# A change to a kernel

A Trainium2 kernel in raw Bass. Each change is traced through the code before it is run; then its result is given, and at the end why.

## The inputs

From the reference program:

~~~python
kernel_name = 'mk_flamingo_gated_d2_seqx_r4_b6da94'
~~~

The reference program's inputs, by name, type and shape:

~~~text
x: float32 [4, 512, 512]
ctx_2048: float32 [4, 512, 512]
mask_BxSxS2_ff0: float32 [4, 512, 512]
g_xattn: float32 [2]
g_ffn: float32 [2]
L0_ffn_w_r: float32 [512]
L0_ffn_b_r: float32 []
L0_ffn_w1: float32 [512, 2048]
L0_ffn_b1: float32 [2048]
L0_ffn_w2: float32 [2048, 512]
L0_ffn_b2: float32 [512]
L1_xattn_wq: float32 [512, 512]
L1_xattn_bq: float32 [512]
L1_xattn_wk: float32 [512, 512]
L1_xattn_bk: float32 [512]
L1_xattn_wv: float32 [512, 512]
L1_xattn_bv: float32 [512]
L1_xattn_wo: float32 [512, 512]
L1_xattn_bo: float32 [512]
L1_ffn_W1: float32 [2048, 512]
L1_ffn_W2: float32 [512, 2048]
~~~

## The kernel

This version passes the check below. Parts that the changes do not touch are left out, as marked.

~~~python
from contextlib import ExitStack
import concourse.bass as bass
from concourse import mybir
F32 = mybir.dt.float32
BF16 = mybir.dt.bfloat16
I32 = mybir.dt.int32
I16 = mybir.dt.int16
F32R = mybir.dt.float32r
FP8 = mybir.dt.float8e4
ALU = mybir.AluOpType
ACT = mybir.ActivationFunctionType
AX = mybir.AxisListType
P = 128
# ... lines 14 to 65 left out
):
    with ExitStack() as ctx:
        sh = Shared()
        C = x.shape[2]
# ... lines 70 to 78 left out
        sh.psum = [ctx.enter_context(nc.psum_tensor(f"psum{i}", [P, 512], F32)) for i in range(8)]
# ... lines 80 to 91 left out
def layer0(nc, sh, x, ctx_in, g_xattn, g_ffn, w_r, b_r, w1, b1, w2, b2, wq, wk, wv, wo, bw1, bw2):
    B, S, C = x.shape
    DF = w1.shape[1]
    T = S // P
# ... lines 96 to 102 left out
    ident, ident_b, ones, gates, psum, psum_b = sh.ident, sh.ident_b, sh.ones, sh.gates, sh.psum, sh.psum_b
    gate_x0, gate_f0 = gates[:, 0:1], gates[:, 2:3]
    with ExitStack() as ctx:
# ... lines 106 to 130 left out
        earlier = sb("earlier", [P, T, S], BF16)
# ... lines 132 to 257 left out
        with nc.Block() as block:
# ... lines 259 to 363 left out
            def _(act):
# ... lines 365 to 376 left out
                def sigmoid(b, n):
# ... lines 378 to 380 left out
                    act.copy(sig_hi[:, n, :], sig[:, n, :]).then_inc(sig_hi_ready, 1)
                def spread_scores(b, bank):
                    act.wait_ge(score_psum, b + 1)
                    act.copy(score_row[min(b, 1)][:, :], bank[:, :]).then_inc(score_row_ready, 1)
                def cross_attend(b, more):
                    sigmoid(b, 0)
                    for c in range(CT_):
                        act.wait_ge(ctxT_psum, b * CT_ + c + 1)
                        act.copy(ctxT_hi[:, c, :], psum[4 + c][:, :]).then_inc(ctxT_hi_ready, 1)
# ... lines 390 to 393 left out
                    if more:
                        centred_highs(b + 1)
                        context_highs(b + 1)
                    for k in range(b, CT_ if b == B - 2 else min(b + 1, B - 2)):
                        act.wait_ge(w1_loaded, k * 16 + 16)
                        act.copy(w1_hi[:, k, :], w1_raw[:, k, :]).then_inc(w1_hi_ready, 1)
# ... lines 400 to 408 left out
                def selected_highs(b):
                    for i in range(2):
                        act.wait_ge(xsel_psum, 2 * b + i + 1)
                        act.copy(xselT_hi[b % 2][:, 2 * i:2 * i + 2, :], sel_bank(2 * b + i)[:, :]).then_inc(xsel_hi_ready, 1)
# ... lines 413 to 441 left out
                def weights(slot):
# ... lines 443 to 455 left out
                    if 1 <= m <= 8:
                        if second:
                            turned_chunk(m - 1, 1)
                        elif m == 8:
# ... lines 460 to 486 left out
            def _(pe):
# ... lines 488 to 492 left out
                def cross_attend(b, more):
# ... lines 494 to 603 left out
            def _(dve):
# ... lines 605 to 668 left out
                def cross_attend(b, more):
                    if more:
# ... lines 671 to 682 left out
                    if more:
# ... lines 684 to 688 left out
                    if more:
# ... lines 690 to 697 left out
                    if more:
# ... lines 699 to 730 left out
                def feed_forward(b, more):
                    if more:
# ... lines 733 to 774 left out
def layer1(nc, sh, ctx_in, mask, bq, bk, bv, bo, out):
    B, S, C = ctx_in.shape
    DF = sh.bw1T.shape[2]
    T = S // P
# ... lines 779 to 781 left out
    HEADS = 16
    HD = C // HEADS
    HPG = P // HD
    GROUPS = HEADS // HPG
    UNITS = GROUPS * HPG * T
    Q_SCALE = float(HD) ** -0.5
    ident, ident_b, ones, psum, psum_b, psum_i = sh.ident, sh.ident_b, sh.ones, sh.psum, sh.psum_b, sh.psum_i
    gate_x1, gate_f1 = sh.gates[:, 1:2], sh.gates[:, 3:4]
    with ExitStack() as ctx:
# ... lines 791 to 803 left out
        attnT = sb("attnT", [P, 2, 256])
# ... lines 805 to 836 left out
        held = sb("held", [P, 16])
# ... lines 838 to 848 left out
        neg_max = sb("neg_max", [P, UNITS])
# ... lines 850 to 855 left out
        probsT = at("probsT", [P, 2, HPG, T, 2 * P], F32, arena)
# ... lines 857 to 879 left out
        wv_in, wq_in, wo_in, wk_in = [at(f"w_in2{i}", [P, CT_, C], F32, q4_at + 8 * K * i) for i in range(4)]
        w_whole = at("w_whole2", [P, 2, CT_, C], BF16, q4_at + 40 * K)
        bias_cols_loaded = sem("bias_cols_loaded")
        bias_rows_loaded = sem("bias_rows_loaded")
        bq_ready = sem("bq_ready")
        chain1 = sem("chain1")
        linear_psum = sem("linear_psum")
        linear_act_ready = sem("linear_act_ready")
        linear_dve_ready = sem("linear_dve_ready")
        x_loaded = sem("x_loaded2")
        c_loaded = sem("c_loaded2")
        m_loaded = sem("m_loaded")
        chain2 = sem("chain2")
        ctxT_psum = sem("ctxT_psum2")
        ctxT_ready = sem("ctxT_ready2")
        k_psum = sem("k_psum")
        k_hi_ready = sem("k_hi_ready")
        k_lo_ready = sem("k_lo_ready")
        k_stacked = sem("k_stacked")
        first_k_stacked = sem("first_k_stacked")
        first_q_stacked = [sem("first_q_stacked_0"), sem("first_q_stacked_1")]
        v_psum = sem("v_psum")
        v_ready = sem("v_ready")
        qx_ready = sem("qx_ready")
        sx_ready = sem("sx_ready")
        sxrow_psum = sem("sxrow_psum")
        sxrow_ready = sem("sxrow_ready")
        qxT_psum = sem("qxT_psum")
        qxT_ready = sem("qxT_ready")
        q_psum = sem("q_psum")
        q_scaled = sem("q_scaled")
        q_hi_ready = sem("q_hi_ready")
        q_lo_ready = sem("q_lo_ready")
        q_stacked = [sem("q_stacked_0"), sem("q_stacked_1")]
        x_used = sem("x_used")
        rstd_q_ready = sem("rstd_q_ready")
        xnq_ready = sem("xnq_ready")
        inv_q_ready = sem("inv_q_ready")
        xnq_rounding = sem("xnq_rounding")
        out_scaled = sem("out_scaled")
        x3_ready = sem("x3_ready")
        score_psum = sem("score_psum2")
        masked_ready = sem("masked_ready")
        probs_ready = sem("probs_ready")
        pT_psum = sem("pT_psum")
        pT_ready = [sem("pT_ready_even"), sem("pT_ready_odd")]
        av_psum = sem("av_psum")
        av_ready = sem("av_ready")
        o_psum = sem("o_psum")
        o_ready = sem("o_ready")
        out_psum = sem("out_psum")
        h_psum = sem("h_psum2")
        h_ready = sem("h_ready2")
        hq_ready = sem("hq_ready")
        hqT_psum = sem("hqT_psum")
        hqT_act_ready = sem("hqT_act_ready")
        hqT_dve_ready = sem("hqT_dve_ready")
        h_inv_ready = sem("h_inv_ready")
        h_rounding = sem("h_rounding")
# ... lines 939 to 954 stand in the diff
            hg, i = divmod(s - LAG - UH - delay - UH + 1, UH)
            return hg if 0 <= hg < HG and i == 0 else None
        def unit(u):
            hg, i = divmod(u, UH)
            return hg, i // 2, 2 * (hg % 2) + i % 2
        LN_LINKS = 2 * T + 3 + 3 * NEWTON_STEPS
        FIRST_LINKS = LN_LINKS + T + 3
        Q_LINKS = LN_LINKS + 2
        CHAIN2 = Q_LINKS + HG + 3 + 1 + LN_LINKS + T + 4 + 4 * T + FQ - 1
        def layer_norm(dve, link, src):
            layer_norm_stats(dve, link, src, stats)
            layer_norm_root(dve, link, stats, mv, var, rstd, nr_a, nr_b)
        with nc.Block() as block:
            @block.gpsimd
            def _(pool):
                def batch(b):
                    for t in range(T):
                        pool.wait_ge(out_scaled, b * T + t + 1)
                        pool.tensor_tensor(xres[:, t, :], xres[:, t, :], xn[:, t, :], ALU.add).then_inc(x3_ready, 1)
                for c, stacked in enumerate(first_q_stacked):
                    pool.wait_ge(q_hi_ready, c + 1)
                    pool.wait_ge(q_lo_ready, c + 1)
                    for g, part in enumerate((q_hi0, q_hi0, q_lo0, q_lo0)):
                        for r in range(HPG):
                            pool.dma_start(q4[HD * g:HD * (g + 1), c * HPG + r, :].bitcast(F32),
                                           part[c][HD * r:HD * (r + 1), :].bitcast(F32)).then_inc(stacked, 16)
                for b in range(B):
                    batch(b)
            @block.sync
            def _(sp):
                def load_context(b, c_in):
                    sp.dma_start(c_in[:, :, :], rows(ctx_in, b)).then_inc(c_loaded, 16)
                def stack_keys(b):
                    sp.wait_ge(k_hi_ready, b * CT_ + CT_)
                    sp.wait_ge(k_lo_ready, b * CT_ + CT_)
                    for g, part in enumerate((k_hi, k_lo, k_hi, k_lo)):
                        for r in range(HPG):
                            sp.dma_start(k4[HD * g:HD * (g + 1), r::HPG, :].bitcast(F32),
                                         part[HD * r:HD * (r + 1), :, :].bitcast(F32)).then_inc(k_stacked, 16)
                def stack_queries(b, q_hi, q_lo):
                    for half in range(2):
                        sp.wait_ge(q_hi_ready, b * CT_ + 2 * half + 2)
                        sp.wait_ge(q_lo_ready, b * CT_ + 2 * half + 2)
                        for g, part in enumerate((q_hi, q_hi, q_lo, q_lo)):
                            for r in range(HPG):
                                heads = slice(2 * half * HPG + r, 2 * (half + 1) * HPG, HPG)
                                sp.dma_start(q4[HD * g:HD * (g + 1), heads, :].bitcast(F32),
                                             part[HD * r:HD * (r + 1), 2 * half:2 * half + 2, :].bitcast(F32)
                                             ).then_inc(q_stacked[half], 16)
                load_context(0, c_in0)
                sp.wait_ge(sh.x2_stored[0], 32)
                sp.dma_start(x_in[:, :, :], tiles(sh.x_mid[0])).then_inc(x_loaded, 16)
                sp.dma_start(bq_col[:, :], bq.rearrange("(c p) -> p c", p=P),
                             allow_slow_non_contiguous=True).then_inc(bias_cols_loaded, 16)
                sp.dma_start(bk_col[:, :], bk.rearrange("(c p) -> p c", p=P),
                             allow_slow_non_contiguous=True).then_inc(bias_cols_loaded, 16)
                sp.dma_start(bv_row[:, :], bv.partition_broadcast(P)).then_inc(bias_rows_loaded, 16)
                sp.dma_start(bo_row[:, :], bo.partition_broadcast(P)).then_inc(bias_rows_loaded, 16)
                for stored in sh.x2_stored:
# ... lines 1014 to 1017 left out
                for g, part in enumerate((k_hi0, k_lo0, k_hi0, k_lo0)):
                    for r in range(HPG):
                        sp.dma_start(k4[HD * g:HD * (g + 1), r, :].bitcast(F32),
                                     part[0][HD * r:HD * (r + 1), :].bitcast(F32)).then_inc(first_k_stacked, 16)
                sp.wait_ge(k_hi_ready, CT_)
                sp.wait_ge(k_lo_ready, CT_)
                for g, part in enumerate((k_hi_rest, k_lo_rest, k_hi_rest, k_lo_rest)):
                    for r in range(HPG):
                        sp.dma_start(k4[HD * g:HD * (g + 1), HPG + r::HPG, :].bitcast(F32),
                                     part[HD * r:HD * (r + 1), :, :].bitcast(F32)).then_inc(k_stacked, 16)
# ... lines 1028 to 1030 left out
                for g, part in enumerate((q_hi_last, q_hi_last, q_lo_rest, q_lo_rest)):
                    for r in range(HPG):
                        sp.dma_start(q4[HD * g:HD * (g + 1), 2 * HPG + r::HPG, :].bitcast(F32),
                                     part[HD * r:HD * (r + 1), :, :].bitcast(F32)).then_inc(q_stacked[1], 16)
                for b in range(B - 1):
                    sp.wait_ge(x_used, b * T + T)
                    load_context(b + 1, c_in)
                    sp.wait_ge(ctxT_psum, (b + 2) * CT_)
                    sp.dma_start(x_in[:, :, :], tiles(sh.x_mid[b + 1])).then_inc(x_loaded, 16)
                    stack_keys(b + 1)
                    stack_queries(b + 1, q_hi, q_lo)
                    for half in range(2):
                        sp.wait_ge(q_stacked[half], (b + 1 + half) * 16 * STACKS)
                    sp.dma_start(m_in[:, :, :], rows(mask, b + 1)).then_inc(m_loaded, 16)
                    sp.wait_ge(x_done, b * T + T + 1)
                    sp.dma_start(rows(out, b), xres[:, :, :]).then_inc(out_stored, 16)
                sp.wait_ge(x_done, B * T + 1)
                sp.dma_start(rows(out, B - 1), xres[:, :, :]).then_inc(out_stored, 16)
                sp.wait_ge(out_stored, 16 * B + 1)
            @block.scalar
            def _(act):
                for c in range(CT_):
                    act.wait_ge(linear_psum, c + 1)
                    act.copy(wqT[:, c, :], psum_b[c][:, 0:C]).then_inc(linear_act_ready, 1)
                for c in range(CT_):
                    act.wait_ge(linear_psum, 2 * CT_ + c + 1)
                    act.copy(wkT[:, c, :], psum[c][:, :]).then_inc(linear_act_ready, 1)
                act.wait_ge(linear_psum, 4 * CT_ + 1)
                act.copy(swo_row[:, :], psum[0][:, :]).then_inc(linear_act_ready, 1)
                def turned_context(b):
                    for c in range(CT_):
                        act.wait_ge(ctxT_psum, b * CT_ + c + 1)
                        act.copy(ctxT[:, c, :], psum[CONTEXT_BANKS[c]][:, :]).then_inc(ctxT_ready, 1)
                def key_highs(b, tiles, k_hi=by_tile(k_hi)):
                    for c in tiles:
                        act.wait_ge(k_psum, b * CT_ + c + 1)
                        act.activation(k_hi[c], psum[4 + c][:, :], ACT.Identity,
                                       bias=bk_col[:, c:c + 1]).then_inc(k_hi_ready, 1)
                def turned_rows(n, qxT=qxT):
                    for i in range(2):
                        act.wait_ge(qxT_psum, 2 * n + i + 1)
                        act.activation(qxT[:, 2 * i:2 * i + 2, :], psum_i[i][:, :], ACT.Identity,
                                       bias=low_col[:, 0:1]).then_inc(qxT_ready, 1)
                def query_scales(b):
                    act.wait_ge(sxrow_psum, b + 1)
                    act.copy(sx_row[:, :], psum[3][:, :]).then_inc(sxrow_ready, 1)
                def normed_queries(b):
                    act.wait_ge(rstd_q_ready, b + 1)
                    for t in range(T):
                        act.activation(xnq[:, t, :], x_in[:, t, :], ACT.Identity, scale=rstd_q[:, t:t + 1],
                                       bias=shift_q[:, t:t + 1]).then_inc(xnq_ready, 1)
                def rounded_queries(b):
                    act.wait_ge(inv_q_ready, b + 1)
                    for t in range(T):
                        act.activation(xnq[:, t, :], xnq[:, t, :], ACT.Identity, scale=inv_q[:, t:t + 1],
                                       bias=turn_col[:, 0:1]).then_inc(xnq_rounding, 1)
                def query_highs(b, q_hi):
                    for c in range(CT_):
                        act.wait_ge(q_scaled, b * CT_ + c + 1)
                        act.activation(q_hi[c], xn[:, c, :], ACT.Identity,
# ... lines 1091 to 1097 stand in the diff
                            hg, r, nt = unit(u)
                            if hg == 1:
                                act.wait_ge(k_stacked, b * 16 * STACKS + 16 * STACKS)
                                act.wait_ge(q_stacked[1], b * 16 * STACKS + 16 * STACKS)
                            if hg >= 2:
                                act.wait_ge(av_psum, b * HG + hg - 1)
                            act.wait_ge(pT_psum, b * UNITS + u + 1)
                            act.copy(probsT[:, (hg + 1) % 2, r, :, (nt % 2) * P:(nt % 2) * P + P],
                                     turn_bank(u)[:, :].rearrange("p (l n) -> p l n", l=T)).then_inc(pT_ready[1], 1)
                        if s < UNITS:
                            u = s
                            hg, r, nt = unit(u)
                            h = (hg // 2) * HPG + r
                            act.wait_ge(masked_ready, b * UNITS + u + 1)
                            if u >= 4:
                                act.wait_ge(pT_psum, b * UNITS + u - 3)
# ... lines 1114 to 1123 stand in the diff
                        if t == 3 and f == 0:
                            act.wait_ge(hqT_psum, b * T * 2 + 2)
                        act.activation(hact[:, t % 3, 512 * f:512 * f + 512], psum[2 + f][:, :], ACT.Silu,
                                       scale=h_unit[:, t:t + 1]).then_inc(h_ready, 1)
                def round_hidden(b, t):
                    act.wait_ge(h_inv_ready, b + 1)
                    act.activation(hact[:, t % 3, :], hact[:, t % 3, :], ACT.Identity, scale=h_inv[:, t:t + 1],
                                   bias=turn_col[:, 0:1]).then_inc(h_rounding, 1)
                def hidden_turned(b, t, banks):
                    for i in banks:
                        act.wait_ge(hqT_psum, (b * T + t) * 2 + i + 1)
                        act.activation(hqT[:, t % 2, 8 * i:8 * i + 8, :], psum_i[i][:, :], ACT.Identity,
                                       bias=low_col[:, 0:1]).then_inc(hqT_act_ready, 1)
                def batch(b, more):
                    attend(b, more)
                    if more:
                        key_highs(b + 1, range(2))
                    turned_rows(3 * b + 1)
                    if more:
                        normed_queries(b)
                        key_highs(b + 1, range(2, CT_))
                        rounded_queries(b)
                        query_scales(b + 1)
                        turned_rows(3 * b + 2, qxqT)
                        turned_rows(3 * b + 3)
                        query_highs(b + 1, by_tile(q_hi))
                        act.wait_ge(k_stacked, (b + 2) * 16 * STACKS)
                    else:
                        turned_rows(3 * b + 2)
                    hidden(b, 0)
                    hidden(b, 1)
                    hidden(b, 2)
                    hidden_turned(b, 0, range(2))
                    hidden(b, 3)
                    hidden_turned(b, 1, range(2))
                    round_hidden(b, 2)
                    hidden_turned(b, 2, range(1))
                    hidden_turned(b, 3, range(1))
                turned_context(0)
                act.wait_ge(bias_cols_loaded, 32)
                act.mul(bq_col[:, :], bq_col[:, :], Q_SCALE).then_inc(bq_ready, 1)
                key_highs(0, range(CT_), k_hi0)
                query_scales(0)
                turned_rows(0)
                act.wait_ge(bq_ready, 1)
                query_highs(0, q_hi0)
                for b in range(B - 1):
                    batch(b, True)
                batch(B - 1, False)
            @block.tensor
            def _(pe):
                for i in range(2):
                    for c in range(CT_):
                        for t in range(CT_):
                            mm = pe.transpose(psum_b[4 * i + c][:, t * P:(t + 1) * P], w_whole[:, i, t, c * P:(c + 1) * P],
                                              ident_b[:, :])
                        mm.then_inc(linear_psum, 1)
                for i, (w, ready) in enumerate(((wk_in, linear_act_ready), (wv_in, linear_dve_ready))):
                    for c in range(CT_):
# ... lines 1183 to 1197 left out
                def context(b, c_in):
                    pe.wait_ge(c_loaded, b * 16 + 16)
                    for c in range(CT_):
                        for t in range(T):
                            mm = pe.transpose(psum[CONTEXT_BANKS[c]][:, t * P:(t + 1) * P], c_in[:, t, c * P:(c + 1) * P],
                                              ident[:, :])
                        mm.then_inc(ctxT_psum, 1)
                def keys(b, tiles):
                    pe.wait_ge(ctxT_ready, b * CT_ + CT_)
                    for o in tiles:
                        for c in range(CT_):
                            mm = pe.matmul(psum[4 + o][:, :], wkT[:, c, o * P:(o + 1) * P], ctxT[:, c, :],
                                           start=(c == 0), stop=(c == CT_ - 1))
                        mm.then_inc(k_psum, 1)
                def values(b, tiles):
                    for t in tiles:
                        pe.wait_ge(k_hi_ready, b * CT_ + t + 1)
                        pe.wait_ge(k_lo_ready, b * CT_ + t + 1)
                        for c in range(CT_):
                            mm = pe.matmul(psum[4 + t][:, :], ctxT[:, c, t * P:(t + 1) * P], wvT[:, c, :],
                                           start=(c == 0), stop=(c == CT_ - 1))
                        mm.then_inc(v_psum, 1)
                def query_rows(b, scale, rounded, ready, count):
                    pe.wait_ge(sx_ready, b + 1)
                    for t in range(T):
                        mm = pe.transpose(psum[3][:, t * P:(t + 1) * P], scale[:, t:t + 1].to_broadcast([P, P]), ident[:, :])
                    mm.then_inc(sxrow_psum, 1)
                    pe.wait_ge(ready, count)
                    turn_rows(rounded)
                def queries(qxT, banks):
                    for o in range(CT_):
                        for c in range(CT_):
                            mm = pe.matmul(banks[o][:, :], wqT[:, c, o * P:(o + 1) * P], qxT[:, c, :],
                                           start=(c == 0), stop=(c == CT_ - 1))
                        mm.then_inc(q_psum, 1)
                def score(b, u):
                    hg, r, nt = unit(u)
                    h = (hg // 2) * HPG + r
                    pe.matmul(psum[u % SCORE_BANKS][:, :], q4[:, h, nt * P:(nt + 1) * P], k4[:, h, :],
                              start=True, stop=True).then_inc(score_psum, 1)
                def first_scores(b):
                    if b == 0:
                        pe.wait_ge(first_k_stacked, 16 * STACKS)
                        pe.wait_ge(first_q_stacked[0], 16 * STACKS)
                    else:
                        pe.wait_ge(k_stacked, b * 16 * STACKS + 16 * STACKS)
                        pe.wait_ge(q_stacked[0], b * 16 * STACKS)
                    for u in range(SCORE_BANKS):
                        score(b, u)
                def attend(b, more):
                    for s in range(STEPS):
                        if SCORE_BANKS <= s < UNITS:
                            u = s
                            if b == 0 and u == UNITS // 4:
                                pe.wait_ge(k_stacked, 16 * STACKS)
                                pe.wait_ge(first_q_stacked[1], 16 * STACKS)
                            if u == UNITS // 2:
                                pe.wait_ge(q_stacked[1], b * 16 * STACKS + 16 * STACKS)
                            pe.wait_ge(probs_ready, b * UNITS + u - SCORE_BANKS + 1)
                            score(b, u)
                        u = s - LAG
                        if 0 <= u < UNITS:
                            pe.wait_ge(probs_ready, b * UNITS + u + 1)
# ... lines 1261 to 1293 stand in the diff
                    pe.matmul(bank[:, 0:1], ident_b[:, :], ident_b[:, 0:1], start=True, stop=True)
                def up(b, t, more=False):
                    for f in range(FQ):
                        if more and f == 2:
                            pe.wait_ge(q_scaled, (b + 2) * CT_)
                        if t >= 1:
                            pe.wait_ge(h_ready, (b * T + t - 1) * FQ + f + 1)
                        hold(psum[2 + f])
                        for c in range(CT_):
                            mm = pe.matmul(psum[2 + f][:, :], qxT[:, c, t * P:(t + 1) * P],
                                           bw1T[:, c, 512 * f:512 * f + 512], start=(c == 0), stop=(c == CT_ - 1))
                        mm.then_inc(h_psum, 1)
                def turn_hidden(b, t):
                    if t == 2:
                        pe.wait_ge(h_rounding, b + 1)
                    else:
                        pe.wait_ge(hq_ready, b * (T - 1) + min(t, 2) + 1)
                    for i in range(2):
                        if t == 3 and i == 1:
                            pe.wait_ge(hqT_dve_ready, 2 * b + 1)
                        elif t >= 1:
                            pe.wait_ge(hqT_act_ready, 6 * b + 2 * t - 1 + i)
                        for j in range(8):
                            mm = pe.transpose(psum_b[i][:, j * P:(j + 1) * P],
                                              low_halves(hact[:, t % 3, (8 * i + j) * P:(8 * i + j + 1) * P]),
                                              ident_b[:, :])
                        mm.then_inc(hqT_psum, 1)
                def down_ready(b, t):
                    pe.wait_ge(hqT_act_ready, 6 * b + min(2 * t + 2, t + 3))
                    if t >= 2:
                        pe.wait_ge(hqT_dve_ready, 2 * b + t - 1)
                        pe.wait_ge(x_done, b * T + t - 1 + 1)
                def down(b, t):
                    hold(psum[6 + t % 2])
                    for f in range(FT):
                        mm = pe.matmul(psum[6 + t % 2][:, :], hqT[:, t % 2, f, :], bw2T[:, f, :],
                                       start=(f == 0), stop=(f == FT - 1))
                    mm.then_inc(down_psum, 1)
                def batch(b, more):
                    attend(b, more)
                    if more:
                        keys(b + 1, range(2))
                    pe.wait_ge(qx_ready, b * 2 * T + 2 * T)
                    turn_rows(xn)
                    pe.wait_ge(qxT_ready, b * 6 + 4)
                    for t in range(T):
                        for c in range(CT_):
                            mm = pe.matmul(psum[(2, 3, 0, 1)[t]][:, :], qxT[:, c, t * P:(t + 1) * P], woT[:, c, :],
                                           start=(c == 0), stop=(c == CT_ - 1))
                        mm.then_inc(out_psum, 1)
                    n = 0
                    if more:
                        n = 2
                        keys(b + 1, range(2, CT_))
                        values(b + 1, range(T - 1))
                        pe.wait_ge(out_scaled, b * T + T)
                        query_rows(b + 1, scale_q, xnq, xnq_rounding, (b + 1) * T)
                        values(b + 1, range(T - 1, T))
                        pe.wait_ge(qxT_ready, b * 6 + 6)
                    pe.wait_ge(qx_ready, b * 2 * T + 3 * T)
                    turn_rows(xn)
                    if more:
# ... lines 1356 to 1358 left out
                    if more:
                        pe.wait_ge(sxrow_ready, b + 2)
                    up(b, 0, more)
# ... lines 1362 to 1375 left out
                    if more:
# ... lines 1377 to 1397 left out
            def _(dve):
# ... lines 1399 to 1403 left out
                dve.tensor_scalar(swq_col[:, :], sh.w_scale[:, 0, :], Q_SCALE, None, ALU.mult).then_inc(chain1, 1)
                for c in range(CT_):
                    dve.wait_ge(linear_psum, 3 * CT_ + c + 1)
                    dve.tensor_copy(wvT[:, c, :], psum[4 + c][:, :]).then_inc(linear_dve_ready, 1)
                dve.memset(held[:, 7:8], 0.0).then_inc(x_done, 1)
                dve.memset(held[:, 8:9], 0.0).then_inc(out_stored, 1)
                dve.wait_ge(chain1, 3)
                def quantize():
                    for t in range(T):
                        dve.tensor_scalar(xn[:, t, :], xn[:, t, :], inv[:, t:t + 1], TURN, ALU.mult,
                                          ALU.add).then_inc(qx_ready, 1)
                def normed(link, src):
                    layer_norm(dve, link, src)
                    for t in range(T):
                        dve.tensor_scalar(xn[:, t, :], src[:, t, :], mv[:, t, 0:1], rstd[:, t:t + 1],
                                          ALU.subtract, ALU.mult).then_inc(link.sem, 1)
                        link.count += 1
                    link.wait()
                def w8_scales(link):
                    link(dve.tensor_reduce(amax[:, :], xn[:, :, :], AX.X, ALU.max, apply_absolute_value=True))
                    link(dve.tensor_scalar(scale[:, :], amax[:, :], 1.0 / QMAX, W8_EPS, ALU.mult, ALU.max))
                    link(dve.reciprocal(inv[:, :], scale[:, :]))
                def key_lows(b, tiles, k_hi=by_tile(k_hi), k_lo=by_tile(k_lo)):
                    for c in tiles:
                        dve.wait_ge(k_hi_ready, b * CT_ + c + 1)
                        dve.scalar_tensor_tensor(k_lo[c], psum[4 + c][:, :], bk_col[:, c:c + 1],
                                                 k_hi[c].bitcast(F32), ALU.add, ALU.subtract).then_inc(k_lo_ready, 1)
                def biased_values(b, tiles):
                    for t in tiles:
                        dve.wait_ge(v_psum, b * T + t + 1)
                        dve.tensor_tensor(vv[:, t, :], psum[4 + t][:, :], bv_row[:, :], ALU.add).then_inc(v_ready, 1)
                def query_rows(b, link):
                    dve.wait_ge(x_loaded, b * 16 + 16)
                    normed(link, x_in)
                    w8_scales(link)
                    dve.memset(held[:, 9:10], 0.0).then_inc(sx_ready, 1)
                    quantize()
                def query_stats(b, link):
                    layer_norm_stats(dve, link, x_in, stats)
                    layer_norm_root(dve, link, stats, mv, var, rstd_q, nr_a, nr_b)
                    dve.scalar_tensor_tensor(shift_q[:, :], mv[:, :, 0], -1.0, rstd_q[:, :],
                                             ALU.mult, ALU.mult).then_inc(rstd_q_ready, 1)
                def query_scales(b, link):
                    dve.wait_ge(xnq_ready, b * T + T)
                    link(dve.tensor_reduce(amax[:, :], xnq[:, :, :], AX.X, ALU.max, apply_absolute_value=True))
                    link(dve.tensor_scalar(scale_q[:, :], amax[:, :], 1.0 / QMAX, W8_EPS, ALU.mult, ALU.max))
                    dve.reciprocal(inv_q[:, :], scale_q[:, :]).then_inc(inv_q_ready, 1)
                    dve.memset(held[:, 9:10], 0.0).then_inc(sx_ready, 1)
                def scaled_queries(b, banks):
                    dve.wait_ge(sxrow_ready, b + 1)
                    for c in range(CT_):
                        dve.wait_ge(q_psum, b * CT_ + c + 1)
                        dve.scalar_tensor_tensor(xn[:, c, :], banks[c][:, :], swq_col[:, c:c + 1], sx_row[:, :],
                                                 ALU.mult, ALU.mult).then_inc(q_scaled, 1)
                def query_lows(b, q_hi, q_lo):
                    for c in range(CT_):
                        dve.wait_ge(q_hi_ready, b * CT_ + c + 1)
                        dve.scalar_tensor_tensor(q_lo[c], xn[:, c, :], bq_col[:, c:c + 1],
                                                 q_hi[c].bitcast(F32), ALU.add, ALU.subtract).then_inc(q_lo_ready, 1)
# ... lines 1463 to 1471 stand in the diff
                def mask_first_scores(b):
                    dve.wait_ge(m_loaded, b * 16 + 16)
                    for u in range(SCORE_BANKS):
                        mask_score(b, u)
                def attend(b, link):
                    for s in range(STEPS):
                        if SCORE_BANKS <= s < UNITS:
                            mask_score(b, s)
                        if RESIDUAL_STEP <= s < RESIDUAL_STEP + T:
                            t = s - RESIDUAL_STEP
                            if b == 0:
                                dve.wait_ge(first_q_stacked[1], 16 * STACKS)
                                dve.wait_ge(q_stacked[1], 16 * STACKS)
                            dve.wait_ge(out_stored, b * 16 + 1)
                            dve.scalar_tensor_tensor(xres[:, t, :], bo_row[:, :], gate_x1, x_in[:, t, :],
                                                     ALU.mult, ALU.add).then_inc(x_used, 1)
                        u = s - LAG
                        if 0 <= u < UNITS and u % 2 == 0:
                            hg, r, nt = unit(u)
                            if hg == 1:
                                dve.wait_ge(k_stacked, b * 16 * STACKS + 16 * STACKS)
                                dve.wait_ge(q_stacked[1], b * 16 * STACKS + 16 * STACKS)
                            if hg >= 2:
                                dve.wait_ge(av_psum, b * HG + hg - 1)
# ... lines 1496 to 1516 stand in the diff
                    if t == 0:
                        for f in range(FQ):
                            dve.wait_ge(h_ready, b * T * FQ + f + 1)
                            dve.tensor_reduce(h_part[:, f:f + 1], hact[:, 0, 512 * f:512 * f + 512], AX.X, ALU.max,
                                              apply_absolute_value=True).then_inc(link.sem, 1)
                            link.count += 1
                        link.wait()
                        link(dve.tensor_reduce(h_amax[:, 0:1], h_part[:, :], AX.X, ALU.max))
                    else:
                        dve.wait_ge(h_ready, (b * T + t + 1) * FQ)
                        link(dve.tensor_reduce(h_amax[:, t:t + 1], hact[:, t % 3, :], AX.X, ALU.max,
                                               apply_absolute_value=True))
                    link(dve.tensor_scalar(h_scale[:, t:t + 1], h_amax[:, t:t + 1], BIT_EPS, 1.0 / QMAX,
                                           ALU.max, ALU.mult))
                    ins = dve.reciprocal(h_inv[:, t:t + 1], h_scale[:, t:t + 1])
                    if t == 2:
                        ins.then_inc(h_inv_ready, 1)
                    else:
                        link(ins)
                def round_hidden(t):
                    dve.tensor_scalar(hact[:, t % 3, :], hact[:, t % 3, :], h_inv[:, t:t + 1], TURN,
                                      ALU.mult, ALU.add).then_inc(hq_ready, 1)
                def row_scale(t, link):
                    link(dve.tensor_scalar(gscale[:, t:t + 1], h_scale[:, t:t + 1], bw_mean[:, 1:2], gate_f1,
                                           ALU.mult, ALU.mult))
                def hidden_turned(b, t):
                    dve.wait_ge(hqT_psum, (b * T + t) * 2 + 2)
                    dve.tensor_scalar(hqT[:, t % 2, 8:16, :], psum_i[1][:, :], -LOW, None, ALU.add).then_inc(hqT_dve_ready, 1)
                def residual(b, t):
                    dve.wait_ge(down_psum, b * T + t + 1)
                    dve.scalar_tensor_tensor(xres[:, t, :], psum[6 + t % 2][:, :], gscale[:, t:t + 1], xres[:, t, :],
                                             ALU.mult, ALU.add).then_inc(x_done, 1)
                def batch(b, more):
                    link = Link(dve, chain2, CHAIN2, b)
                    link.count = FIRST_LINKS
                    attend(b, link)
                    dve.wait_ge(o_ready, b * HG + HG)
                    w8_scales(link)
                    quantize()
                    link(dve.tensor_scalar(gscale[:, :], scale[:, :], gate_x1, None, ALU.mult))
                    if more:
                        key_lows(b + 1, range(1))
                        dve.wait_ge(x_loaded, b * 16 + 32)
                        query_stats(b, link)
                        key_lows(b + 1, range(1, 2))
                    def residual_stats(t):
                        dve.wait_ge(x3_ready, b * T + t + 1)
                        dve.bn_stats(stats[:, t, :], xres[:, t, :]).then_inc(link.sem, 1)
                        link.count += 1
                    for t in range(T):
                        dve.wait_ge(out_psum, b * T + t + 1)
                        dve.scalar_tensor_tensor(xn[:, t, :], psum[(2, 3, 0, 1)[t]][:, :], gscale[:, t:t + 1], swo_row[:, :],
                                                 ALU.mult, ALU.mult).then_inc(out_scaled, 1)
                        if not more and t >= 2:
                            residual_stats(t - 2)
                    if more:
                        query_scales(b, link)
                        key_lows(b + 1, range(2, 3))
                    for t in range(0 if more else T - 2, T):
                        residual_stats(t)
                    if more:
# ... lines 1578 to 1583 left out
                    if more:
# ... lines 1585 to 1591 left out
                    if more:
# ... lines 1593 to 1610 left out
                    if more:
                        mask_first_scores(b + 1)
                    residual(b, 3)
                    assert link.count == FIRST_LINKS + CHAIN2 - (0 if more else Q_LINKS), link.count
# ... lines 1615 to 1649 left out
~~~

## The check

Each version is built for the chip and then run in the instruction-level simulator with its race detector on. The run must end, and the outputs must be finite and agree with the reference within bounds. A version can fail by a data race, a semaphore race, a deadlock, NaN or inf, wrong values, a read of memory that it has not written, or a refusal by the build. The simulator fills memory that was never written with NaN and refuses most reads of bytes that still belong to an earlier tile.

## Change 1, to the kernel above

~~~diff
--- before.py
+++ after.py
@@ -939,16 +939,17 @@
         down_psum = sem("down_psum")
         x_done = sem("x_done")
         out_stored = sem("out_stored")
-        LAG = 3
+        LAG = 4
         RESIDUAL_STEP = 24
-        SCORE_BANKS, TURN_BANKS = 3, 3
+        SCORE_BANKS, TURN_BANKS = 4, 3
         HALF = 2 * P
         HG = 2 * GROUPS
         UH = UNITS // HG
         STACKS = HPG * 4
-        AV_STEPS = 4
-        STEPS = UNITS + LAG + UH + 3
-        CONTEXT_BANKS = (0, 1, 2, 4)
+        AV_STEPS = 2
+        STEPS = UNITS + LAG + UH - 1
+        OUT_BANK = 7
+        CONTEXT_BANKS = (0, 1, 2, 3)
         def turn_bank(u):
             return psum[SCORE_BANKS + u % TURN_BANKS]
         def past_half_group(s, delay):
@@ -1091,7 +1092,7 @@
                                        bias=bq_col[:, c:c + 1]).then_inc(q_hi_ready, 1)
                 def attend(b, more):
                     for s in range(STEPS):
-                        if more and s == UNITS + LAG + 1:
+                        if more and s == UNITS + LAG + 2:
                             turned_context(b + 1)
                         u = s - LAG
                         if 0 <= u < UNITS and u % 2 == 1:
@@ -1114,10 +1115,10 @@
                             act.activation(probs[:, u % 4, :], psum[u % SCORE_BANKS][:, :], ACT.Exp, scale=-1.0,
                                            bias=neg_max[:, u:u + 1],
                                            accum_out=prob_sum[:, nt, h:h + 1]).then_inc(probs_ready, 1)
-                        hg = past_half_group(s, 1)
+                        hg = past_half_group(s, -6)
                         if hg is not None:
                             act.wait_ge(av_psum, b * HG + hg + 1)
-                            act.copy(attnT[:, hg % 2, :], psum[6 + hg % 2][:, 0:HALF]).then_inc(av_ready, 1)
+                            act.copy(attnT[:, hg % 2, :], psum[OUT_BANK][:, 0:HALF]).then_inc(av_ready, 1)
                 def hidden(b, t):
                     for f in range(FQ):
                         act.wait_ge(h_psum, (b * T + t) * FQ + f + 1)
@@ -1261,33 +1262,35 @@
                             if u >= TURN_BANKS:
                                 v = u - TURN_BANKS
                                 pe.wait_ge(pT_ready[v % 2], b * (UNITS // 2) + v // 2 + 1)
+                            elif b and SCORE_BANKS + u == OUT_BANK - 1:
+                                pe.wait_ge(x_done, b * T)
                             for l in range(T):
                                 mm = pe.transpose(turn_bank(u)[:, l * P:(l + 1) * P], probs[:, u % 4, l * P:(l + 1) * P], ident[:, :])
                             mm.then_inc(pT_psum, 1)
                         hg, i = divmod(s - LAG - UH, UH)
-                        if 0 <= hg < HG and i % AV_STEPS == 0:
+                        if 0 <= hg < HG and i in (0, AV_STEPS):
                             if i == 0:
                                 for k in range(2):
                                     pe.wait_ge(pT_ready[k], b * (UNITS // 2) + (hg + 1) * UH // 2)
                                 if more and hg == HG - 1:
                                     context(b + 1, c_in)
-                                if hg >= 2:
-                                    pe.wait_ge(o_ready, b * HG + hg - 1)
+                                if hg:
+                                    pe.wait_ge(o_ready, b * HG + hg)
                                 else:
                                     pe.wait_ge(x_done, b * T + 1)
-                            for l in range(T * i // UH, T * (i + AV_STEPS) // UH):
+                            for l in range(T * i // (2 * AV_STEPS), T * (i + AV_STEPS) // (2 * AV_STEPS)):
                                 for r in range(HPG):
                                     h = (hg // 2) * HPG + r
-                                    mm = pe.matmul(psum[6 + hg % 2][HD * r:HD * (r + 1), 0:HALF],
+                                    mm = pe.matmul(psum[OUT_BANK][HD * r:HD * (r + 1), 0:HALF],
                                                    vv[:, l, h * HD:(h + 1) * HD],
                                                    probsT[:, (hg + 1) % 2, r, l, :], start=(l == 0), stop=(l == T - 1))
                             if l == T - 1:
                                 mm.then_inc(av_psum, 1)
-                        hg = past_half_group(s, 3)
+                        hg = past_half_group(s, -2)
                         if hg is not None:
                             pe.wait_ge(av_ready, b * HG + hg + 1)
                             for k in range(2):
-                                mm = pe.transpose(psum[6 + hg % 2][:, HALF + k * P:HALF + (k + 1) * P],
+                                mm = pe.transpose(psum[OUT_BANK][:, HALF + k * P:HALF + (k + 1) * P],
                                                   attnT[:, hg % 2, k * P:(k + 1) * P], ident[:, :])
                             mm.then_inc(o_psum, 1)
                 def hold(bank):
@@ -1463,9 +1466,6 @@
                 def mask_score(b, u):
                     hg, r, nt = unit(u)
                     dve.wait_ge(score_psum, b * UNITS + u + 1)
-                    if u >= 4:
-                        dve.wait_ge(probs_ready, b * UNITS + u - 3)
-                    dve.memset(held[:, u % 4:u % 4 + 1], 0.0)
                     bank = psum[u % SCORE_BANKS]
                     dve.tensor_tensor_reduce(bank[:, :], bank[:, :], m_in[:, nt, :], -1.0, LOWEST,
                                              ALU.add, ALU.min, neg_max[:, u:u + 1]).then_inc(masked_ready, 1)
@@ -1496,21 +1496,21 @@
                             dve.wait_ge(pT_psum, b * UNITS + u + 1)
                             dve.tensor_copy(probsT[:, (hg + 1) % 2, r, :, (nt % 2) * P:(nt % 2) * P + P],
                                             turn_bank(u)[:, :].rearrange("p (l n) -> p l n", l=T)).then_inc(pT_ready[0], 1)
-                        hg = past_half_group(s, 2)
+                        hg = past_half_group(s, -2)
                         if hg is not None:
                             g, n0 = hg // 2, 2 * (hg % 2)
                             dve.wait_ge(probs_ready, b * UNITS + (hg + 1) * UH)
                             dve.reciprocal(prob_inv[:, n0:n0 + 2, g * HPG:(g + 1) * HPG],
                                            prob_sum[:, n0:n0 + 2, g * HPG:(g + 1) * HPG]).then_inc(link.sem, 1)
                             link.count += 1
-                        hg = past_half_group(s, 3)
+                        hg = past_half_group(s, -1)
                         if hg is not None:
                             g, n0 = hg // 2, 2 * (hg % 2)
                             link.wait()
                             dve.wait_ge(o_psum, b * HG + hg + 1)
                             dve.tensor_tensor(
                                 xn[:, n0:n0 + 2, g * P:(g + 1) * P].rearrange("p t (r d) -> p t r d", r=HPG),
-                                psum[6 + hg % 2][:, HALF:2 * HALF].rearrange("p (t r d) -> p t r d", t=2, r=HPG),
+                                psum[OUT_BANK][:, HALF:2 * HALF].rearrange("p (t r d) -> p t r d", t=2, r=HPG),
                                 prob_inv[:, n0:n0 + 2, g * HPG:(g + 1) * HPG].unsqueeze(3).broadcast_to([P, 2, HPG, HD]),
                                 ALU.mult).then_inc(o_ready, 1)
                 def hidden_scales(b, t, link):
~~~

### Trace

1. The hunks in order.
- Constants: LAG 3→4, SCORE_BANKS 3→4 (banks 0-3), turn banks now 4-6, AV_STEPS 2, STEPS, OUT_BANK 7, CONTEXT_BANKS (0,1,2,3).
- Scalar engine: `turned_context` trigger moves; the attnT copy has delay -6 and reads bank 7.
- PE: a new `x_done` wait for bank 6, AV on steps i = 0 and 2, an `o_ready` wait for every hg after 0, output transposes at delay -2 into bank 7.
- DVE: `mask_score` loses a `probs_ready` wait and a memset of `held[:, 0:4]`.
- DVE: reciprocal at delay -2, output multiply at delay -1, bank 7.

2. Sizes. The printed indexing fits C = 512 and T = 4, so HD = 32, HPG = 4, GROUPS = 4, UNITS = 64, HG = 8, UH = 8. `past_half_group` gives s = 19 + delay + 8hg. The scalar copy falls at 13+8hg, PE transposes and the DVE reciprocal at 17+8hg, the multiply at 18+8hg. AV falls at 12+8hg and 14+8hg. For hg = 7 these are 69, 73, 73, 74, 68 and 70. STEPS = 64+4+8-1 = 75, so s ends at 74 and no half group is cut off.

3. AV split. For i = 0, `range(T * i // 4, T * (i + 2) // 4)` is l = 0,1; for i = 2 it is l = 2,3. `av_psum` rises at l = 3, once per hg. Each r writes its own 32-partition quadrant, and start is set only at l = 0. Turn transposes between the halves go to banks 4-6. Does anything start a group in bank 7 between l = 1 and l = 2? Output transposes come at 17+8hg, after the group ends, so the bits survive, as the Trainium skill's PSUM page describes them per bank and quadrant.

4. Can the scalar engine block itself at step 13? It waits for `av_psum` hg+1, raised by PE at step 14.
- PE step 14 scores unit 14 after probs_ready 11, transposes unit 10 after probs_ready 11, and needs `pT_ready[1]` for unit 7, copied in scalar step 11.
- PE step 13 needs unit 6's copy, from DVE step 10.
- PE step 12 needs all of units 0-7 turned; those copies fall at scalar step 11 or DVE step 10.

Nothing after scalar step 13 is required, and adding 8hg shifts everything equally.

5. Rest of the loop. PE step 17 waits for `av_ready`, given at scalar step 13. DVE step 18 waits for `o_psum` from PE 17. PE step 20 (hg = 1) waits for `o_ready` 1 from DVE 18, whose mask needs only score 18. At hg = 7, PE 68 needs `o_ready` 7 from DVE step 66. No cycle appears.

6. Bank 7 reuse. AV of hg overwrites columns 0:256 and the next transposes columns 256:512. The scalar read of hg-1 is closed by `av_ready` before PE's transposes; the DVE read is closed by `o_ready >= b*HG+hg`. For hg = 0, `x_done >= b*T+1` counts the initial memset plus 4b residuals, so residual(b-1,3), the last reader of bank 7, has finished.

7. Bank 6 now receives unit 2's transpose at PE step 6. Its earlier user is `down` for t = 2, read by `residual(b-1, 2)`. x_done after that is 1 + 4(b-1) + 3 = 4b, exactly `pe.wait_ge(x_done, b * T)`. The branch is reached because u = 2 is below TURN_BANKS. All increments come from DVE in order. Residual 2 precedes attend on DVE, so the wait is met. In batch 0, bank 6 last held values t = 2, read by `biased_values`; its call is in omitted lines. Old banks 4 and 5 held values t = 0 and 1 and were equally overwritten by units 1 and 2, behind the same probs_ready chain.

8. Score ring. Score u writes bank u%4 after probs_ready u-3, so exp of u-4 has read it. Exp u overwrites `probs[:, u % 4]` after pT_psum u-3, so unit u-4 is turned; with LAG 4 PE gives that in step u. Unit 4: PE step 4 scores after exp 0, transposes unit 0, then exp 4 may run. The last trip, 63, waits for unit 59's transposes at PE step 63. Turn bank u%3 waits for the copy of u-3, done in step u+1 by its engine while PE uses it at u+4.

9. Does the removed DVE wait protect anything? It said exp of u-4 is done. `score_psum` u+1 already follows PE's probs_ready u-3, so the bank is protected transitively. `neg_max` has one column per unit, and columns of the previous batch were read before PE's last probs_ready waits. No printed line reads `held`. Consecutive masks use different banks and columns, so none reads its predecessor's result.

10. Bank 3 as a score bank. For the next batch, first_scores' call is omitted, yet banks 0 and 1 carry the hidden transposes, so it must follow turn_hidden(b, 3). That waits for hq_ready 3b+3, after h_ready for all of t = 3, hence after bank 3 was read. For batch 0, first_q_stacked[0] needs q_lo of c = 0, which reads xn and follows scaled_queries; that waits for sxrow_ready, so bank 3's scale rows are consumed. Unit 3 is head 1, inside the first stack.

11. Context banks. At s = 68 PE writes banks 0-3; at s = 67 it waited for probs_ready of unit 63, so every exp read is complete. The scalar engine turns context at 70, after its wait at 69 that PE step 70 satisfies. `keys` waits for all four ctxT_ready before bank 3 is reused for out_psum. At startup the scalar engine reads bank 3 (wkT) before bank 0 (swo), so a guard on bank 0 covers bank 3; query_rows(0) relative to keys(0) is in omitted lines, while the scalar order puts key_highs first.

12. After attend, keys write banks 4 and 5 once all 64 pT_ready counts were waited at s = 68; keys 2-3 write banks 6-7 after `qx_ready`, which follows o_ready. The attnT slot of hg-2 was transposed by PE before av_psum of hg. prob_inv has eight reciprocals, so the link count is unchanged.

13. No failing access was found. The riskiest new one is unit 2's transpose into bank 6 after the previous batch's down product; `pe.wait_ge(x_done, b * T)` closes it with the exact count. Remaining doubt lies in the omitted batch-0 order around banks 3 and 6. The forecast is a pass.

Verdict before the run: it passes the check (chance of passing: 83 in 100).

### Result

The version passed the check. It also gave the right result on a Trainium2 chip.

## Why change 1 passed

A near version failed with a data race:

~~~text
PsumBankConflict: PSUM bank conflict (core 0): PE WRITE(psum7) and the earlier DVE READ(psum7) both use PSUM bank 7, partitions 0-31, and nothing orders them: the earlier instruction is DVE instruction #516 and engine PE is only synchronized with DVE instructions through #509.
Prior Instruction I-9687 : DVE TensorTensor wait:S[o_psum]>=1 out=[dt.float32@xn2_set:[[2048, 128], [512, 2], [1, 128]]] in=[dt.float32@psum7_set+256:[[512, 128], [1, 256]], dt.float32@prob_inv_set:[[64, 128], [16, 2], [1, 4], [0, 32]]] op=AluOpType.mult  update:S[o_ready]++1
[cut]
~~~

From that version to this one (the hunks that bear on the fault; 6 others are left out):

~~~diff
--- before.py
+++ after.py
@@ -1275,7 +1275,9 @@
                                 if more and hg == HG - 1:
                                     context(b + 1, c_in)
-                                if hg == 0:
+                                if hg:
+                                    pe.wait_ge(o_ready, b * HG + hg)
+                                else:
                                     pe.wait_ge(x_done, b * T + 1)
-                            for l in range(T * i // UH, T * (i + AV_STEPS) // UH):
+                            for l in range(T * i // (2 * AV_STEPS), T * (i + AV_STEPS) // (2 * AV_STEPS)):
                                 for r in range(HPG):
                                     h = (hg // 2) * HPG + r
@@ -1285,9 +1287,7 @@
                             if l == T - 1:
                                 mm.then_inc(av_psum, 1)
-                        hg = past_half_group(s, 0)
+                        hg = past_half_group(s, -2)
                         if hg is not None:
                             pe.wait_ge(av_ready, b * HG + hg + 1)
-                            if hg:
-                                pe.wait_ge(o_ready, b * HG + hg)
                             for k in range(2):
                                 mm = pe.transpose(psum[OUT_BANK][:, HALF + k * P:HALF + (k + 1) * P],
~~~

The easiest place to break was the single output bank. All half groups now share `psum[OUT_BANK]`. DVE reads columns 256:512 of one half group while PE may start the next half group's product in columns 0:256. The Trainium skill's PSUM page gives the rule: two engines on one bank and quadrant collide even at disjoint columns.

The line that keeps it right is `pe.wait_ge(o_ready, b * HG + hg)`, placed under `if i == 0` before the AV matmuls. For hg = 1 in batch 0 it waits for one DVE multiply.

The near version had that wait only before the output transposes. Its AV start asked for `x_done` at `hg == 0` and for nothing from the multiply afterwards. The message shows it: the DVE multiply with `wait:S[o_psum]>=1`, reading `psum7_set+256`, is instruction #516, while PE was synchronized only through #509. The PE writer is not printed; it is likely the AV matmul of hg = 1. The hunks shown do not print the near version's delay for that multiply, so its step there cannot be counted. In the passing version PE step 20 needs DVE's turned copies only up to unit 14, made at DVE step 18; the multiply for hg = 0 comes after that copy in the same step, and the moved wait orders it.

The trace in hindsight. The forecast was right. Step 6 decided it: it split bank 7's readers, closing the scalar read by `av_ready` and the DVE read by `o_ready`. Recounted: multiply at 18+8hg, next AV start at 20+8hg, `x_done` 4b+1. Step 7's 4b and step 8's ring counts also hold. Step 13 ranked bank 6 as riskiest, while the near run failed on bank 7, which step 6 had already closed. Steps 7, 10 and 11 rested partly on left-out lines: the calls of `biased_values`, `first_scores` and the startup context. The race-detector run settles their order for the checker; the chip run adds one right result.

To carry over. When a change folds two alternating PSUM banks into one, check that the first matmul of each new round, not only a later write, waits for the last other-engine reader of that bank, whichever columns it reads.
